# Start-up ordering between the Pool-made constants and TensorE's list transposes in a two-layer GNN kernel

A Trainium2 kernel in raw Bass, reviewed for correctness before it was run.

## The reference

~~~python
import numpy as np
import jax
import jax.numpy as jnp
def _softmax(x, axis=-1):
    return jax.nn.softmax(x, axis=axis)
def _gelu(x):
    return jax.nn.gelu(x, approximate=True)
def _silu(x):
    return jax.nn.silu(x)
def _sigmoid(x):
    return jax.nn.sigmoid(x)
def _layernorm(x, axis=-1, eps=1e-05):
    m = jnp.mean(x, axis=axis, keepdims=True)
    v = jnp.var(x, axis=axis, keepdims=True)
    return (x - m) / jnp.sqrt(v + eps)
def _scatter_add(tgt, idx, src, axis=0):
    return tgt.at[idx].add(src)
def _segment_sum(src, seg, n):
    return jax.ops.segment_sum(src, seg, n)
kernel_name = 'mk_gnn_resnorm_d2_gnn_r8_8e4340'
def setup_inputs(seed: int=0):
    np.random.seed(seed)
    _w = jnp.asarray
    def _rec_inputs():
        import jax
        import jax.numpy as jnp
        _gk = jax.random.key(seed)
        x = -0.0003713 + 1 * jax.random.normal(jax.random.fold_in(_gk, 1), (6250, 256), jnp.float32)
        _s = jax.random.randint(jax.random.fold_in(_gk, 2), (50000,), 0, 6250, jnp.int32)
        _d = jax.random.randint(jax.random.fold_in(_gk, 3), (50000,), 0, 6250, jnp.int32)
        _loop = jnp.arange(6250, dtype=jnp.int32)
        src = jnp.concatenate([_s, _d, _loop])
        dst = jnp.concatenate([_d, _s, _loop])
        _o = jnp.argsort(dst, stable=True)
        src = src[_o]
        dst = dst[_o]
        edge_attr_256 = 5.93493e-05 + 1.00006 * jax.random.normal(jax.random.fold_in(_gk, 11), (106250, 256), jnp.float32)
        return (x, src, dst, edge_attr_256)
    x, src, dst, edge_attr_256 = _rec_inputs()
    def _L0_gnn_setup():
        import jax, jax.numpy as jnp
        import numpy as np
        N, E, D = (6250, 37500, 256)
        BN_EPS = 1e-05
        def _bn(z, gamma, beta, mean, var):
            return (z - mean) * jax.lax.rsqrt(var + BN_EPS) * gamma + beta
        key = jax.random.key(seed)
        ks = jax.random.split(key, 8)
        s = 1.0 / np.sqrt(D)
        return {'x': jax.random.normal(ks[0], (N, D), dtype=jnp.float32), 'edge_index': jax.random.randint(ks[1], (2, E), 0, N, dtype=jnp.int64), 'edge_attr': jax.random.normal(ks[2], (E, D), dtype=jnp.float32), 'W1': jax.random.normal(ks[3], (D, D), dtype=jnp.float32) * s, 'b1': jnp.zeros((D,), jnp.float32), 'W2': jax.random.normal(ks[4], (D, D), dtype=jnp.float32) * s, 'b2': jnp.zeros((D,), jnp.float32), 'bn1_gamma': jnp.ones((D,), jnp.float32), 'bn1_beta': jnp.zeros((D,), jnp.float32), 'bn1_mean': jnp.zeros((D,), jnp.float32), 'bn1_var': jnp.ones((D,), jnp.float32), 'bn2_gamma': jnp.ones((D,), jnp.float32), 'bn2_beta': jnp.zeros((D,), jnp.float32), 'bn2_mean': jnp.zeros((D,), jnp.float32), 'bn2_var': jnp.ones((D,), jnp.float32)}
    _L0_gnn_all = _L0_gnn_setup()
    _L0_gnn_in = {k: v for k, v in _L0_gnn_all.items() if k in ('W1', 'b1', 'W2', 'b2', 'bn1_gamma', 'bn1_beta', 'bn1_mean', 'bn1_var', 'bn2_gamma', 'bn2_beta', 'bn2_mean', 'bn2_var')}
    del _L0_gnn_all
    def _L1_gnn_setup():
        import jax, jax.numpy as jnp
        import numpy as np
        N, E, D = (2500, 40000, 256)
        EPS = 1e-05
        def _layer_norm(x, gamma, beta):
            mu = jnp.mean(x, axis=-1, keepdims=True)
            var = jnp.mean(jnp.square(x - mu), axis=-1, keepdims=True)
            return (x - mu) * jax.lax.rsqrt(var + EPS) * gamma + beta
        key = jax.random.key(seed)
        ks = jax.random.split(key, 12)
        s = 1.0 / np.sqrt(D)
        s2 = 1.0 / np.sqrt(2 * D)
        return {'node_embeddings': jax.random.normal(ks[0], (N, D), jnp.float32), 'edge_index': jax.random.randint(ks[1], (2, E), 0, N, jnp.int64), 'edge_embeddings': jax.random.normal(ks[2], (E, D), jnp.float32), 'W1m': jax.random.uniform(ks[3], (D, D), jnp.float32, -s, s), 'b1m': jnp.zeros((D,), jnp.float32), 'W2m': jax.random.uniform(ks[4], (D, D), jnp.float32, -s, s), 'b2m': jnp.zeros((D,), jnp.float32), 'W1u': jax.random.uniform(ks[5], (D, 2 * D), jnp.float32, -s, s), 'b1u': jnp.zeros((2 * D,), jnp.float32), 'W2u': jax.random.uniform(ks[6], (2 * D, D), jnp.float32, -s2, s2), 'b2u': jnp.zeros((D,), jnp.float32), 'gamma': jnp.ones((D,), jnp.float32), 'beta': jnp.zeros((D,), jnp.float32)}
    _L1_gnn_all = _L1_gnn_setup()
    _L1_gnn_in = {k: v for k, v in _L1_gnn_all.items() if k in ('W1m', 'b1m', 'W2m', 'b2m', 'W1u', 'b1u', 'W2u', 'b2u', 'gamma', 'beta')}
    del _L1_gnn_all
    return {'x': x, 'src': src, 'dst': dst, 'edge_attr_256': edge_attr_256, 'L0_gnn_W1': _L0_gnn_in['W1'], 'L0_gnn_b1': _L0_gnn_in['b1'], 'L0_gnn_W2': _L0_gnn_in['W2'], 'L0_gnn_b2': _L0_gnn_in['b2'], 'L0_gnn_bn1_gamma': _L0_gnn_in['bn1_gamma'], 'L0_gnn_bn1_beta': _L0_gnn_in['bn1_beta'], 'L0_gnn_bn1_mean': _L0_gnn_in['bn1_mean'], 'L0_gnn_bn1_var': _L0_gnn_in['bn1_var'], 'L0_gnn_bn2_gamma': _L0_gnn_in['bn2_gamma'], 'L0_gnn_bn2_beta': _L0_gnn_in['bn2_beta'], 'L0_gnn_bn2_mean': _L0_gnn_in['bn2_mean'], 'L0_gnn_bn2_var': _L0_gnn_in['bn2_var'], 'L1_gnn_W1m': _L1_gnn_in['W1m'], 'L1_gnn_b1m': _L1_gnn_in['b1m'], 'L1_gnn_W2m': _L1_gnn_in['W2m'], 'L1_gnn_b2m': _L1_gnn_in['b2m'], 'L1_gnn_W1u': _L1_gnn_in['W1u'], 'L1_gnn_b1u': _L1_gnn_in['b1u'], 'L1_gnn_W2u': _L1_gnn_in['W2u'], 'L1_gnn_b2u': _L1_gnn_in['b2u'], 'L1_gnn_gamma': _L1_gnn_in['gamma'], 'L1_gnn_beta': _L1_gnn_in['beta']}
def reference(x, src, dst, edge_attr_256, L0_gnn_W1, L0_gnn_b1, L0_gnn_W2, L0_gnn_b2, L0_gnn_bn1_gamma, L0_gnn_bn1_beta, L0_gnn_bn1_mean, L0_gnn_bn1_var, L0_gnn_bn2_gamma, L0_gnn_bn2_beta, L0_gnn_bn2_mean, L0_gnn_bn2_var, L1_gnn_W1m, L1_gnn_b1m, L1_gnn_W2m, L1_gnn_b2m, L1_gnn_W1u, L1_gnn_b1u, L1_gnn_W2u, L1_gnn_b2u, L1_gnn_gamma, L1_gnn_beta):
    import jax
    import jax.numpy as jnp
    def _L0_gnn_ref(x, edge_index, edge_attr, W1, b1, W2, b2, bn1_gamma, bn1_beta, bn1_mean, bn1_var, bn2_gamma, bn2_beta, bn2_mean, bn2_var):
        import jax, jax.numpy as jnp
        import numpy as np
        N, E, D = (6250, 37500, 256)
        BN_EPS = 1e-05
        def _bn(z, gamma, beta, mean, var):
            return (z - mean) * jax.lax.rsqrt(var + BN_EPS) * gamma + beta
        src, dst = (edge_index[0], edge_index[1])
        msg = jax.nn.relu(x[src] + edge_attr)
        agg = jax.ops.segment_sum(msg, dst, num_segments=x.shape[0])
        conv_out = x + agg
        h = x + conv_out
        f = _bn(h, bn1_gamma, bn1_beta, bn1_mean, bn1_var)
        f = jax.nn.gelu(f @ W1.T + b1, approximate=False)
        f = f @ W2.T + b2
        return _bn(h + f, bn2_gamma, bn2_beta, bn2_mean, bn2_var)
    def _L1_gnn_ref(node_embeddings, edge_index, edge_embeddings, W1m, b1m, W2m, b2m, W1u, b1u, W2u, b2u, gamma, beta):
        import jax, jax.numpy as jnp
        import numpy as np
        N, E, D = (2500, 40000, 256)
        EPS = 1e-05
        def _layer_norm(x, gamma, beta):
            mu = jnp.mean(x, axis=-1, keepdims=True)
            var = jnp.mean(jnp.square(x - mu), axis=-1, keepdims=True)
            return (x - mu) * jax.lax.rsqrt(var + EPS) * gamma + beta
        src = edge_index[0]
        dst = edge_index[1]
        n = node_embeddings.shape[0]
        h = node_embeddings[src] + edge_embeddings
        h = jax.nn.gelu(h @ W1m + b1m, approximate=False)
        messages = h @ W2m + b2m
        agg = jax.ops.segment_sum(messages, dst, num_segments=n)
        deg = jax.ops.segment_sum(jnp.ones((dst.shape[0], 1), node_embeddings.dtype), dst, num_segments=n)
        agg = agg / jnp.maximum(deg, 1.0)
        u = jax.nn.gelu(agg @ W1u + b1u, approximate=False) @ W2u + b2u
        return _layer_norm(node_embeddings + u, gamma, beta)
    edge_index = jnp.stack([src, dst])
    x = _layernorm(x + _L0_gnn_ref(x, edge_index, edge_attr_256, L0_gnn_W1, L0_gnn_b1, L0_gnn_W2, L0_gnn_b2, L0_gnn_bn1_gamma, L0_gnn_bn1_beta, L0_gnn_bn1_mean, L0_gnn_bn1_var, L0_gnn_bn2_gamma, L0_gnn_bn2_beta, L0_gnn_bn2_mean, L0_gnn_bn2_var), axis=-1)
    x = _layernorm(x + _L1_gnn_ref(x, edge_index, edge_attr_256, L1_gnn_W1m, L1_gnn_b1m, L1_gnn_W2m, L1_gnn_b2m, L1_gnn_W1u, L1_gnn_b1u, L1_gnn_W2u, L1_gnn_b2u, L1_gnn_gamma, L1_gnn_beta), axis=-1)
    return x
_drawn_inputs = setup_inputs
def setup_inputs(seed=0):
    import zlib
    import numpy as np
    out = dict(_drawn_inputs(seed))
    spreads = {'L0_gnn_b1': (0.0, 0.8),
     'L0_gnn_b2': (0.0, 0.633),
     'L0_gnn_bn1_gamma': (1.0, 0.2),
     'L0_gnn_bn1_beta': (0.0, 0.8),
     'L0_gnn_bn1_mean': (0.0, 0.8),
     'L0_gnn_bn1_var': (1.0, 0.2),
     'L0_gnn_bn2_gamma': (1.0, 0.2),
     'L0_gnn_bn2_beta': (0.0, 0.789),
     'L0_gnn_bn2_mean': (0.0, 0.692),
     'L0_gnn_bn2_var': (1.0, 0.2),
     'L1_gnn_b1m': (0.0, 0.8),
     'L1_gnn_b2m': (0.0, 0.8),
     'L1_gnn_b1u': (0.0, 0.531),
     'L1_gnn_b2u': (0.0, 0.304),
     'L1_gnn_gamma': (1.0, 0.2),
     'L1_gnn_beta': (0.0, 0.1)}
    factors = {'L1_gnn_W1m': 4.119, 'L1_gnn_W2m': 2.903, 'L1_gnn_W1u': 2.812}
    for name, (base, spread) in spreads.items():
        noise = np.random.default_rng([zlib.crc32(name.encode()), seed]).standard_normal(out[name].shape)
        drawn = base * np.exp(spread * noise) if base else spread * noise
        out[name] = jnp.asarray(drawn.astype(out[name].dtype))
    for name, factor in factors.items():
        out[name] = (out[name] * factor).astype(out[name].dtype)
    return out
~~~

## The kernel before

This version failed with a data race:

~~~text
RaceCondition: Single-core race (core 0)
READ(ident) without proper synchronization with prior op WRITE(ident) which is Pool instruction #11, but this READ is only synchronized with Pool instructions through #9.
Prior Instruction I-5770 :  PL TensorScalarAffineSelect out=[dt.float32@ident_set:[[128, 128], [1, 128]]] in=[R[Pool_val_1065353216_5771], dt.float32@ident_set:[[128, 128], [1, 128]]] base=0 pattern=[[-1, 128]] channel_multiplier=1 compare_op=AluOpType.not_equal fill_value=nan  update:S[consts_made]++1
Current Instruction I-13915 :  PE Matmult wait:S[ends_ready]>=1 out=[dt.float32@bank0_set:[[512, 128], [1, 104]]] in=[dt.float32@ident_set:[[128, 104], [1, 104]], dt.float32@node_set:[[5632, 104], [8, 128]]] start_tensor_calc=True stop_tensor_calc=True is_transpose=True tile_size=(128, 128) tile_position=(0, 0) 
~~~

Parts that the change does not touch are left out, as marked.

~~~python
from collections import namedtuple
from contextlib import ExitStack
import numpy as np
import concourse.bass as bass
from concourse import mybir
ALU = mybir.AluOpType
ACT = mybir.ActivationFunctionType
AX_X = mybir.AxisListType.X
F32 = mybir.dt.float32
F32R = mybir.dt.float32r
I32 = mybir.dt.int32
P = 128
D = 256
KD = D // P
TILES = 8
PAIRS = TILES // 2
GROUP = TILES * P
WIN = 80
CHUNK = 242
BLK = 2
ROUND = 16
PER_ROUND = ROUND // PAIRS
ERING = 8
AHEAD = 3
ZBANKS = 4
EPS = 1e-5
OUTSIDE = -1.0e6
RSQRT_GUESS = 1597463007.0
VT = ["L0_b1", "L0_b2", "bn1_gamma", "bn1_beta", "bn1_mean", "bn1_var",
      "bn2_gamma", "bn2_beta", "bn2_mean", "bn2_var", "b2m", "b2u", "b1u_lo", "b1u_hi"]
VR = ["b1m", "gamma", "beta"]
A_AT, B_AT = 24, 30
STAGES_A = dict(xt=-10, xc=0, h=0, f=1, z1=2, d0=1, d1=2, d2=3, g=4, z2=5, t=7, u=8, uT=9, st=11, dev0=12, dev1=13,
                x1=14, x1T=15, xa=15, xb=16, x1Ts=17, xab=18, y0=18, y1=18, yr=20, y=22)
STAGES_B = dict(xa=0, xb=8, q=0, v0=3, g0=4, v1=7, g=8, w0=11, w1=12, r=13, dev0=16, dev1=17, t=20, s=21, ss=24,
                o=33, out=35)
DEV_A, DEV_B = 17, 17
ENDING = 80
NO = -10 ** 6
LAST_A = dict(
# ... lines 41 to 47 left out
LAST_B = dict(
# ... lines 49 to 53 left out
LAST_SUMS = 7
COPIES = (None, -16, -15, -11, -7, -3, 0)
TURNS = (-16, -12, -10, -7, -3, 1, 4)
ADDITIONS = (-16, -15, -13, -10, -6, -2, 1)
# ... lines 58 to 78 left out
def build(nc, x, xT, src, dst, edge, edgeT, w1T, w2T, w1m, w2mT, w1u, w2u, vt, vr, out):
    N = x.shape[0]
    E = edge.shape[0]
    full = E // GROUP
    G = -(-E // GROUP)
    M = G * PAIRS
    repeated = G * GROUP - E
    NW = -(-N // WIN)
    NPAD = N + WIN
    R = N // CHUNK
    ROUNDS = R + 1
    left = N - R * CHUNK
    C = R + 2
    H2 = w1u.shape[1]
    KH = H2 // P
    TURN = 512 - (KD + 1) * WIN
# ... lines 95 to 98 left out
    LOOP_A, LOOP_B = (3, ROUNDS - 1), (4, ROUNDS - 1)
    A_END, B_END = M + max(LAST_A["degrees"]), M + max(LAST_B["out"])
    LAST = C - 5
# ... lines 102 to 131 left out
    y_dram = nc.dram_tensor("y_scratch", [N, D], F32, kind="Internal").ap()
    xa_dram = nc.dram_tensor("xa_scratch", [N, D], F32, kind="Internal").ap()
    xb_dram = nc.dram_tensor("xb_scratch", [N, D], F32, kind="Internal").ap()
    z_dram = nc.dram_tensor("z_scratch", [G, P, AHEAD * D], F32, kind="Internal").ap()
    with ExitStack() as ctx:
        def sb(name, shape, dt=F32):
            return ctx.enter_context(nc.sbuf_tensor(name, shape, dt))
        def sem(name):
            return ctx.enter_context(nc.semaphore(name))
        def sems(name, n):
            return [sem(f"{name}{i}") for i in range(n)]
        bank = [ctx.enter_context(nc.psum_tensor(f"bank{i}", [P, 512], F32)) for i in range(8)]
# ... lines 144 to 150 left out
        with ExitStack() as first:
            def sb_first(name, shape):
                return first.enter_context(nc.sbuf_tensor(name, shape, F32))
# ... lines 154 to 244 left out
        src_first, ends_in = sem("src_first"), sems("ends_in", 2)
        consts_made = sem("consts_made")
        tiny = sem("tiny")
        win_ready, win_spread, extent_ready, counted, general_made = map(
# ... lines 249 to 434 left out
        def _(pool):
            def gather(table, sources, n):
                g, j = divmod(n, PAIRS)
                for t in range(2):
# ... lines 439 to 442 left out
                    ).then_inc(m_in[n % ROUND], 16)
            pool.iota(iota_i[:], pattern=[[1, WIN]], base=0, channel_multiplier=0).then_inc(consts_made, 1)
            pool.iota(place[:], pattern=[[1, 1]], base=0, channel_multiplier=1).then_inc(consts_made, 1)
            pool.memset(ident[:], 0.0).then_inc(consts_made, 1)
            pool.memset(eps[:], EPS).then_inc(consts_made, 1)
            pool.memset(root[:], -0.5).then_inc(consts_made, 1)
            pool.wait_ge(consts_made, 5)
            pool.affine_select(out=ident[:], in_=ident[:], compare_op=ALU.not_equal, fill=1.0, base=0,
                               pattern=[[-1, P]], channel_multiplier=1).then_inc(consts_made, 1)
            pool.wait_ge(src_first, 16)
            for n in range(2 * PAIRS):
# ... lines 454 to 490 left out
        def _(act):
            whole = full // 16 * 16
            for i, array in enumerate((dst, src)):
                for g0, g1 in ((0, whole), (whole, full)):
                    act.dma_start(ends_i[i][g0:g1, :], array[g0 * GROUP:g1 * GROUP].rearrange("(g e) -> g e", e=GROUP)
                                  ).then_inc(ends_in[i], 16)
                act.dma_start(ends_i[i][full:G, :], array[E - GROUP:E].rearrange("(a e) -> a e", a=1)
                              ).then_inc(ends_in[i], 16)
            act.dma_start(win_i[:, 0:full], dst[0:full * GROUP].rearrange("(a g e) -> a g e", a=1, e=GROUP)[:, :, 0],
                          allow_slow_non_contiguous=True).then_inc(win_in, 16)
            act.dma_start(win_i[:, full:G], dst[E - GROUP:E - GROUP + 1].rearrange("(a b) -> a b", a=1)
                          ).then_inc(win_in, 16)
            act.wait_ge(acc_zero, 1)
            act.copy(acc[:], zero[:].unsqueeze(2).broadcast_to([P, KD + 1, NPAD])).then_inc(acc_zero, 1)
            act.wait_ge(bn_made, 1)
            act.wait_ge(general_made, 1)
            is_general = act.value_load(general[0:1, 0:1], min_val=0, max_val=1)
            def keep_weights():
                act.wait_ge(w_fused, 1)
                for k in range(KD):
                    act.copy(wmu_sb[:, k, :], bank[2 + k][:]).then_inc(w_kept, 1)
            def keep_bias():
                act.wait_ge(w_fused, 2)
                act.copy(bmu_hi[:], bank[2][0:1, :]).then_inc(w_kept, 1)
            def node_a(i, s):
                for c in due_a("xc", i, s):
                    w, t = span(c)[1], tiles_a(c)
                    if ending(c):
                        act.wait_ge(xt_x_in, 16)
                        act.wait_ge(pair_summed, M - PAIRS)
                    else:
                        act.wait_ge(xt_in, 16 * c + 16)
                    if later(c):
                        act.wait_ge(a_u, c)
                    for k in range(KD):
                        last = act.activation(t.xc[:, k, 0:w], t.xt[:, k, 0:w], ACT.Identity, bias=bn_c[:, 1, k:k + 1])
                    last.then_inc(a_xc, 1)
                for c in due_a("f", i, s):
                    w, t = span(c)[1], tiles_a(c)
                    act.wait_ge(a_h, c + 1)
                    if later(c):
                        act.wait_ge(a_z1, c)
                    for k in range(KD):
                        last = act.activation(t.f[:, k, 0:w], t.h[:, k, 0:w], ACT.Identity,
                                              bias=bn_c[:, 0, k:k + 1], scale=bn_s[:, 0, k:k + 1])
                    last.then_inc(a_f, 1)
                for c in due_a("g", i, s):
                    w, t = span(c)[1], tiles_a(c)
                    act.wait_ge(a_z1, c + 1)
                    if later(c):
                        act.wait_ge(a_z2, c)
                    for k in range(KD):
                        last = act.activation(t.g[:, k, 0:w], node_bank(c, 0)[:, k * CHUNK:k * CHUNK + w], ACT.Gelu,
                                              bias=vec("L0_b1", k))
                    last.then_inc(a_g, 1)
                for c in due_a("x1", i, s):
                    (rows, blocks), t, m = rows_of(c), tiles_a(c), small(c)
                    act.wait_ge(a_rs, c + 1)
                    if later(c):
                        act.wait_ge(a_x1T, c)
                        act.wait_ge(a_xab, 2 * c)
                    for b in range(blocks):
                        last = act.activation(t.x1[0:rows, b, :], node_bank(c, 1)[0:rows, b * D:(b + 1) * D], ACT.Identity,
                                              bias=m.nb[0:rows, b:b + 1], scale=m.rs[0:rows, b:b + 1])
                    last.then_inc(a_x1, 1)
                for c in due_a("x1Ts", i, s):
                    w, t = span(c)[1], tiles_a(c)
                    act.wait_ge(a_x1T, c + 1)
                    if later(c):
                        act.wait_ge(a_y, c)
                    act.copy(t.x1T[:, :, 0:w],
                             node_bank(c, 1)[:, 0:KD * CHUNK].rearrange("p (k n) -> p k n", n=CHUNK)[:, :, 0:w]
                             ).then_inc(a_x1Ts, 1)
            def node_b(i, s):
                for half, (stage, made, done) in enumerate((("g0", b_v0, b_g0), ("g", b_v, b_g))):
                    for c in due_b(stage, i, s):
                        w, t = span(c)[1], tiles_b(c)
                        act.wait_ge(made, c + 1)
                        if later(c):
                            act.wait_ge(b_w, c)
                        for k in range(KD):
                            last = act.activation(t.g2[:, half, k, 0:w], v_bank(c, half)[:, k * CHUNK:k * CHUNK + w],
                                                  ACT.Gelu, bias=vec(("b1u_lo", "b1u_hi")[half], k))
                        last.then_inc(done, 1)
                for c in due_b("o", i, s):
                    (rows, blocks), t, m = rows_of(c), tiles_b(c), small(c)
                    act.wait_ge(b_nb, c + 1)
                    if later(c) and not apart_b(c):
                        act.wait_ge(o_out, 16 * c)
                    for b in range(blocks):
                        act_scale = m.rs[0:rows, blocks + b:blocks + b + 1]
                        last = act.activation(t.o[0:rows, b, :], t.s[0:rows, b, :], ACT.Identity,
                                              bias=m.nb[0:rows, b:b + 1], scale=act_scale)
                    last.then_inc(b_o, 1)
            def move_edges(i, s):
                act.wait_ge(e_in[s % ERING], e_used(i, s))
                if not (known(i) and ROUND * i + s < 2):
                    act.wait_ge(added, ROUND * i + s - 1)
                act.copy(e_bank(s)[:], e_all[:, s % ERING, :]).then_inc(e_moved, 1)
            def relu(i, s):
                act.wait_ge(added, ROUND * i + s + 1)
                act.activation(m_sb[s], m_sb[s], ACT.Relu).then_inc(act_made, 1)
            def keep_two(i, q):
                act.wait_ge(z_ahead0, PER_ROUND * i + q + 1)
                if not (known(i) and PER_ROUND * i + q < 2):
                    act.wait_ge(z_out[q % 2], 32 * i + 16 * (q // 2))
                act.copy(zc_sb[q % 2][:, 0:2 * D], ahead_bank[0][:]).then_inc(z_kept0, 1)
            def keep_third(i, q):
                act.wait_ge(z_ahead, PER_ROUND * i + q + 1)
                act.copy(zc_sb[q % 2][:, 2 * D:3 * D], ahead_bank[1][:, 0:D]).then_inc(z_kept, 1)
            def put_z(i, s, taken):
                act.wait_ge(e_in[s % ERING], e_used_again(i, s))
                if not (known(i) and ROUND * i + s < ZBANKS):
                    act.wait_ge(taken, ROUND * i + s - ZBANKS + 1)
                lo = D if s % PAIRS == 2 else 0
                if lo:
                    act.wait_ge(z_made, 3 * (PER_ROUND * i + s // PAIRS) + 3)
                act.copy(z_bank(s)[:, lo:2 * D], e_all[:, s % ERING, lo:2 * D]).then_inc(z_put, 1)
            def gelu(i, s):
                act.wait_ge(added, M + ROUND * i + s + 1)
                if not (known(i) and ROUND * i + s < ZBANKS):
                    act.wait_ge(pair_summed, M + ROUND * i + s - ZBANKS + 1)
                act.activation(m_hi[s % ZBANKS][:], z_bank(s)[:], ACT.Gelu).then_inc(act_high, 1)
                act.activation(z_bank(s)[:], z_bank(s)[:], ACT.Gelu).then_inc(act_made, 1)
            def copy_sums(first, i, q):
                h = PER_ROUND * i + q
                act.wait_ge(pair_summed, first + PAIRS * h + PAIRS)
                if not (known(h) and first == 0 and h < 2):
                    act.wait_ge(sum_turned, first // PAIRS + h - 1)
                act.copy(sum_n[q % 2][:], bank[q % 2][0:WIN, 0:D + 1]).then_inc(sum_copied, 1)
            def first_pass(i, s):
                if not known(i) or i * ROUND + s < M:
                    relu(i, s)
                after = (i, s + 2) if s + 2 < ROUND else (i + 1, s + 2 - ROUND)
                if not known(i) or ROUND * after[0] + after[1] < M:
                    move_edges(*after)
                q, j = divmod(s, PAIRS)
                if j == 3 and (not known(i) or PER_ROUND * i + q < G - 1):
                    keep_two(i, q)
                if known(i) and i * ROUND + s == M - 2:
                    keep_third(i, q)
                before = (i, q - 1) if q else (i - 1, PER_ROUND - 1)
                if j == 0 and (not known(i) or 0 <= PER_ROUND * before[0] + before[1] < G):
                    if not (known(i) and i * ROUND + s == M):
                        keep_third(*before)
                    copy_sums(0, *before)
                    if known(i) and i * ROUND + s == M:
                        keep_two(*before)
                if known(i) and i == 0:
                    if s == 8:
                        keep_weights()
                    if s == 11:
                        keep_bias()
                node_a(i, s)
            def second_pass(i, s):
                q, j = divmod(s, PAIRS)
                if not known(i) or i * ROUND + s < M:
                    if j == 1:
                        put_z(i, s + 1, act_low)
                    gelu(i, s)
                    if j == 1:
                        put_z(i, s + 2, act_low)
                before = (i, q - 2) if q >= 2 else (i - 1, q - 2 + PER_ROUND)
                if j == 0 and (not known(i) or 0 <= PER_ROUND * before[0] + before[1] < G - LAST_SUMS + 1):
                    copy_sums(M, *before)
                if last_group(COPIES, i, s):
                    copy_sums(M, *last_group(COPIES, i, s))
                node_b(i, s)
            def relu_general(i, q):
                for j in range(PAIRS):
                    move_edges(i, PAIRS * q + j)
                    relu(i, PAIRS * q + j)
                keep_two(i, q)
                keep_third(i, q)
            def gelu_general(i, q):
                for j in range(2, PAIRS):
                    put_z(i, PAIRS * q + j, gen_added)
                for j in range(PAIRS):
                    s = PAIRS * q + j
                    act.wait_ge(gen_added, ROUND * i + s + 1)
                    act.activation(m_sb[s], m_sb[s], ACT.Gelu).then_inc(act_made, 1)
            with act.If(is_general > 0):
                keep_weights()
                keep_bias()
                groups(act, relu_general, 1, ROUNDS)
                rounds(act, node_a, *LOOP_A, A_END)
                groups(act, gelu_general, 1, ROUNDS)
                rounds(act, node_b, *LOOP_B, B_END)
            with act.Else():
                move_edges(0, 0)
                move_edges(0, 1)
                rounds(act, first_pass, *LOOP_A, A_END)
                rounds(act, second_pass, *LOOP_B, B_END)
        @block.tensor
        def _(pe):
            def turn_ends(i, by_place, to):
                rows = ends_f[i].rearrange("g (p u) -> g u p" if by_place else "g (u p) -> g u p", u=TILES)
                for u in range(TILES):
                    last = pe.transpose(bank[to + u // 4][:, u % 4 * G:(u % 4 + 1) * G], rows[:, u, :], ident[0:G, 0:G])
                last.then_inc(lists_turned, 1)
            pe.wait_ge(consts_made, 4)
            pe.wait_ge(ends_ready, 1)
            turn_ends(0, True, 0)
            pe.wait_ge(extent_ready, 1)
            pe.matmul(bank[4][:, 0:1], ones[:], extent[:, 2:3], start=True, stop=True).then_inc(counted, 1)
            pe.wait_ge(ends_ready, 2)
            turn_ends(1, True, 2)
            turn_ends(0, False, 6)
            pe.wait_ge(lists_made, 1)
            turn_ends(1, False, 0)
            pe.wait_ge(lists_made, 4)
            pe.wait_ge(w1m_in, 16)
            is_general = pe.value_load(general[0:1, 0:1], min_val=0, max_val=1)
            def fuse_weights():
                pe.wait_ge(consts_in, 16 * 6)
                for i in range(KD):
                    for k in range(KD):
                        last = pe.matmul(bank[2 + i][:], w2mT_sb[:, k, i * P:(i + 1) * P], w1u_sb[:, k, :],
                                         start=(k == 0), stop=(k == KD - 1))
                last.then_inc(w_fused, 1)
            def fuse_bias():
                pe.wait_ge(vt_in, 16)
                pe.wait_ge(w_kept, KD)
                for k in range(KD):
                    pe.matmul(bank[2][0:1, :], vec("b2m", k), w1u_sb[:, k, :], start=(k == 0), stop=(k == KD - 1))
                pe.matmul(bank[3][:, 0:D], ones[0:1, :], b2u_row[:].rearrange("a k p -> a (k p)"), start=True, stop=True
                          ).then_inc(w_fused, 1)
            def dense(psum, weights, values, w):
                for i in range(KD):
                    for k in range(KD):
                        last = pe.matmul(psum[:, i * CHUNK:i * CHUNK + w], weights[:, k, i * P:(i + 1) * P],
                                         values[:, k, 0:w], start=(k == 0), stop=(k == KD - 1))
                return last
            def node_a(i, s):
                for c in due_a("z1", i, s):
                    pe.wait_ge(a_f, c + 1)
                    if ending(c):
                        if c == R:
                            pe.wait_ge(added, M - 1)
                        else:
                            pe.wait_ge(z_kept0, G)
                    elif later(c):
                        pe.wait_ge(a_t, c)
                    else:
                        pe.wait_ge(w_kept, KD + 3)
                    dense(node_bank(c, 0), w1T_sb, tiles_a(c).f, span(c)[1]).then_inc(a_z1, 1)
                for c in due_a("z2", i, s):
                    pe.wait_ge(a_g, c + 1)
                    dense(node_bank(c, 0), w2T_sb, tiles_a(c).g, span(c)[1]).then_inc(a_z2, 1)
                for c in due_a("uT", i, s):
                    rows, blocks = rows_of(c)
                    pe.wait_ge(a_u, c + 1)
                    if ending(c):
                        if c == R:
                            pe.wait_ge(added, M)
                        else:
                            pe.wait_ge(z_kept, G)
                    if later(c):
                        pe.wait_ge(a_yr, c)
                    for b in range(blocks):
                        for k in range(KD):
                            last = pe.transpose(node_bank(c, 1)[0:rows, b * D + k * P:b * D + (k + 1) * P],
                                                tiles_a(c).u[:, k, b * rows:(b + 1) * rows], ident[:])
                    last.then_inc(a_uT, 1)
                for c in due_a("x1T", i, s):
                    rows, blocks = rows_of(c)
                    if ending(c):
                        pe.wait_ge(x_x1, c - R + 1)
                    else:
                        pe.wait_ge(a_x1, c + 1)
                    for b in range(blocks):
                        for k in range(KD):
                            last = pe.transpose(node_bank(c, 1)[:, k * CHUNK + b * rows:k * CHUNK + (b + 1) * rows],
                                                tiles_a(c).x1[0:rows, b, k * P:(k + 1) * P], ident[0:rows, 0:rows])
                    last.then_inc(a_x1T, 1)
                for b in range(BLK):
                    for c in due_a(("y0", "y1")[b], i, s):
                        rows, blocks = rows_of(c)
                        pe.wait_ge(a_x1Ts, c + 1)
                        for k in range(KD):
                            last = pe.matmul(node_bank(c, 1)[0:rows, b * D:(b + 1) * D],
                                             tiles_a(c).x1T[:, k, b * rows:(b + 1) * rows],
                                             w1m_sb[:, k, :], start=(k == 0), stop=(k == KD - 1))
                        if b == blocks - 1:
                            last.then_inc(a_y, 1)
            def node_b(i, s):
                for half, (stage, made) in enumerate((("v0", b_v0), ("v1", b_v))):
                    for c in due_b(stage, i, s):
                        w, t = span(c)[1], tiles_b(c)
                        if half and not ending(c):
                            pe.wait_ge(b_g0, c + 1)
                        if not half:
                            pe.wait_ge(b_q, c + 1)
                            if later(c):
                                pe.wait_ge(b_r, c)
                        for f in range(KD):
                            psum = v_bank(c, half)[:, f * CHUNK:f * CHUNK + w]
                            m = slice((half * KD + f) * P, (half * KD + f + 1) * P)
                            for k in range(KD):
                                pe.matmul(psum, wmu_sb[:, k, m], t.q[:, k, 0:w], start=(k == 0), stop=False)
                            pe.matmul(psum, bmu_lo[:, m], t.some[:, 0:w], start=False, stop=False)
                            last = pe.matmul(psum, bmu_hi[:, m], t.some[:, 0:w], start=False, stop=True)
                        last.then_inc(made, 1)
                for b in range(BLK):
                    for c in due_b(("w0", "w1")[b], i, s):
                        rows, blocks = rows_of(c)
                        if b == 0:
                            pe.wait_ge(b_g, c + 1)
                            if known(c) and c == 0:
                                pe.wait_ge(w2u_in, 16)
                        for k in range(KH):
                            last = pe.matmul(w_bank(c)[0:rows, b * D:(b + 1) * D],
                                             tiles_b(c).g2[:, k // KD, k % KD, b * rows:(b + 1) * rows],
                                             w2u_sb[:, k, :], start=(k == 0), stop=(k == KH - 1))
                        if b == blocks - 1:
                            last.then_inc(b_w, 1)
            def turn_sums(psum, sums, degrees):
                for k in range(KD):
                    last = pe.matmul(psum[:, TURN + k * WIN:TURN + (k + 1) * WIN], sums[:, k * P:(k + 1) * P],
                                     ident[0:WIN, 0:WIN], start=True, stop=True, is_transpose=True, skip_group_check=True)
                if degrees:
                    last = pe.matmul(psum[:, TURN + KD * WIN:512], sums[:, D:D + 1].broadcast_to([WIN, P]),
                                     ident[0:WIN, 0:WIN], start=True, stop=True, skip_group_check=True)
                return last
            def tile_sums(psum, selection, slot, u):
                return pe.matmul(psum[:, 0:D + 1], selection[:, u, :].bitcast(F32), m_all[:, slot, u % 2, 0:D + 1],
                                 start=(u == 0), stop=(u == TILES - 1), skip_group_check=True)
            def sum_all_windows(h, q):
                pe.sem_inc(gen_go, 1)
                with pe.Fori(0, NW) as k:
                    n = h * NW + k
                    pe.wait_ge(gen_sel, n + 1)
                    pe.wait_ge(gen_acc, n + 1)
                    for u in range(TILES):
                        last = tile_sums(bank[0], sel[0], PAIRS * q + u // 2, u)
                    last.then_inc(gen_seg, 1)
                    pe.wait_ge(gen_copied, n + 1)
                    turn_sums(bank[0], sum_n[0], True).then_inc(gen_turned, 1)
                pe.wait_ge(gen_seg, (h + 1) * NW)
                pe.sem_inc(pair_summed, PAIRS)
            def ahead(i, q, a):
                if a == 0:
                    pe.wait_ge(ez_in[q % 2], ez_used(i, q))
                if a != 1 and not (known(i) and PER_ROUND * i + q < 1):
                    pe.wait_ge(z_kept if a else z_kept0, PER_ROUND * i + q)
                for k in range(KD):
                    last = pe.matmul(ahead_bank[a // 2][:, a % 2 * D:(a % 2 + 1) * D],
                                     ez_sb[q % 2][:, k, a * P:(a + 1) * P],
                                     w1m_sb[:, k, :], start=(k == 0), stop=(k == KD - 1))
                if a:
                    last.then_inc(z_ahead if a == AHEAD - 1 else z_ahead0, 1)
            def sums(i, s):
                q, j = divmod(s, PAIRS)
                g = PER_ROUND * i + q
                pe.wait_ge(act_made, ROUND * i + s + 1)
                if j == 0:
                    pe.wait_ge(sel_made, g + 1)
                    if not (known(g) and g < 2):
                        pe.wait_ge(acc_done, g - 1)
                for u in (2 * j, 2 * j + 1):
                    last = tile_sums(bank[q % 2], sel[q % 2], s, u)
                last.then_inc(pair_summed, 1)
            def turn_group(first, i, q):
                h = first + PER_ROUND * i + q
                pe.wait_ge(sum_copied, h + 1)
                if first:
                    pe.wait_ge(acc_done, h)
                turn_sums(bank[2 if first else q % 2], sum_n[q % 2], first == 0).then_inc(sum_turned, 1)
            def product(i, s, taken):
                pe.wait_ge(e_in[s % ERING], e_used_again(i, s))
                if not (known(i) and ROUND * i + s < ZBANKS):
                    pe.wait_ge(taken, ROUND * i + s - ZBANKS + 1)
                for t in range(2 if s % PAIRS < 2 else 1):
                    for k in range(KD):
                        last = pe.matmul(z_bank(s)[:, t * D:(t + 1) * D], eT_sb[s % ERING][:, k, t * P:(t + 1) * P],
                                         w1m_sb[:, k, :], start=(k == 0), stop=(k == KD - 1))
                last.then_inc(z_made, 1)
            def sums_split(i, s):
                q, j = divmod(s, PAIRS)
                h = G + PER_ROUND * i + q
                pe.wait_ge(act_low, ROUND * i + s + 1)
                if j == 0:
                    pe.wait_ge(sel_made, h + 1)
                    if known(h) and h < G + 2:
                        pe.wait_ge(acc_done, G)
                    else:
                        pe.wait_ge(sum_copied, h - 1)
                for t in range(2):
                    u = 2 * j + t
                    for part in (m_lo, m_hi):
                        last = pe.matmul(bank[q % 2][:, 0:D], sel[q % 2][:, u, :], part[s % ZBANKS][:, t * D:(t + 1) * D],
                                         start=(u == 0 and part is m_lo), stop=(u == TILES - 1 and part is m_hi),
                                         skip_group_check=True)
                last.then_inc(pair_summed, 1)
            def first_pass(i, s):
                q, j = divmod(s, PAIRS)
                if not known(i) or i * ROUND + s < M:
                    if known(i) and PER_ROUND * i + q == G - 1:
                        if j < 3:
                            ahead(i, q, (0, 2, 1)[j])
                    elif j != 1:
# ... lines 892 to 947 left out
        def _(dve):
# ... lines 949 to 994 left out
            dve.wait_ge(bn_made, 1)
            dve.wait_ge(consts_made, 4)
            dve.tensor_copy(iota[:], iota_i[:])
            link(dve.tensor_scalar(repeat[:], place[:], float(full), OUTSIDE, ALU.is_equal, ALU.mult))
# ... lines 999 to 1345 left out
def kernel(**inputs):
# ... lines 1347 to 1362 left out
    args = {k: nc.dram_tensor(f"in_{k}", v.shape, mybir.dt.from_np(v.dtype), kind="ExternalInput").ap()
            for k, v in arrays.items()}
    out = nc.dram_tensor("out", list(a["x"].shape), F32, kind="ExternalOutput").ap()
# ... lines 1366 to 1369 left out
~~~

## The change

Pool builds the kernel's small constants at start-up: two iotas, the identity matrix and two filled tiles, each counted on `consts_made`. TensorE needs the finished identity before it transposes the edge-end lists and, later, node rows and segment sums. The change has TensorE wait for the whole series of constants, the `affine_select` that writes the identity's diagonal included, which removes the reported race on `ident`.

~~~diff
--- before.py
+++ after.py
@@ -687,9 +687,9 @@
                 rows = ends_f[i].rearrange("g (p u) -> g u p" if by_place else "g (u p) -> g u p", u=TILES)
                 for u in range(TILES):
                     last = pe.transpose(bank[to + u // 4][:, u % 4 * G:(u % 4 + 1) * G], rows[:, u, :], ident[0:G, 0:G])
                 last.then_inc(lists_turned, 1)
-            pe.wait_ge(consts_made, 4)
+            pe.wait_ge(consts_made, 6)
             pe.wait_ge(ends_ready, 1)
             turn_ends(0, True, 0)
             pe.wait_ge(extent_ready, 1)
             pe.matmul(bank[4][:, 0:1], ones[:], extent[:, 2:3], start=True, stop=True).then_inc(counted, 1)
~~~

## The check

The check is the build for the chip, then a run in the instruction-level simulator with its race detector on. The run must end, and the outputs must be finite and agree with the reference within bounds. The ways it can end:

A. it passes
B. a data race: two accesses to the same memory (SBUF, PSUM or DRAM) that nothing orders, a PSUM bank conflict among them
C. a semaphore race: a wait that different increments can meet, or an increment or clear that is not ordered with a wait and can change what the wait sees
D. deadlock or hang: instructions wait on each other for ever, whether the build finds the cycle, the simulator stops, or the run times out
E. NaN or inf turns up in an output or on the way
F. wrong values: finite, but they differ from the reference by more than the check allows
G. a read of memory that was never written or still holds another tile's data, or an access out of bounds
H. the build refuses the kernel: no space, an operand or instruction that the hardware rules do not allow, or a check of the builder such as low-precision accumulation
I. the chip stops the program with an error

## The review, before the run

**Counts on `consts_made`.** The visible increments, all by Pool in program order, are:
- `iota_i`: 1
- `place`: 2
- `memset(ident)`: 3
- `memset(eps)`: 4
- `memset(root)`: 5
- `affine_select` on `ident`: 6

The old wait of 4 was met once `eps` was filled, two increments before the diagonal was written. That agrees with the tool's message, which places the missing write after the last Pool instruction that PE was ordered with. With 6, the wait cannot be met until the last write to `ident` completes. No visible instruction of another engine increments this semaphore, so the threshold has one meaning.

**Within Pool.** `affine_select` reads and rewrites `ident` in place. `pool.wait_ge(consts_made, 5)` stands before it and covers the zero fill at 3. The five earlier writes go to separate tiles, so they need no order among themselves. `not_equal` with pattern `[[-1, P]]` and `channel_multiplier=1` keeps zero where p - j is non-zero and fills 1.0 on the diagonal.

**Deadlock.** PE's new wait needs the Pool instruction behind `pool.wait_ge(consts_made, 5)`, which needs only Pool's own first five increments. Pool's wait on `src_first` comes after `affine_select`, so no load gates the sixth increment. No visible Pool wait on PE precedes it. The total is exactly 6, so the threshold is reachable.

**Other readers of `ident` on PE.** `turn_ends`, the `uT` and `x1T` transposes and `turn_sums` all follow the new wait in PE program order, in both arms of the `If`. One wait orders every read. No visible code writes `ident` again.

**The DVE wait.** `dve.wait_ge(consts_made, 4)` is unchanged. The visible reads after it are `iota_i` (1) and `place` (2), and both are covered. It also covers `eps`, but not `root` at 5.

The readers of `eps` and `root` are in omitted lines. If Pool reads them, its wait of 5 covers both. If DVE reads `root` after waiting on `lists_turned`, the new PE wait orders it through PE. A DVE or ACT read of `root` before any such chain would race. None is visible, and the ACT code shown reads neither tile.

**Shapes and banks at the first PE work.**
- E = 106250 gives G = 104, full = 103 and M = 416.
- `turn_ends` writes four blocks of 104 columns per bank, 416 of 512.
- The calls use banks 0 and 1, then 2 and 3, then 6 and 7. They return to 0 and 1 only after `lists_made` reaches 1.
- The count matmul uses bank 4.
- `ident[0:G, 0:G]` matches the 104-partition input rows.
- All G rows of `ends_i` are loaded: 0 to 96, 96 to 103, and the last from `array[E - GROUP:E]`. The 246 repeated edges are what `repeat` and `OUTSIDE` are for.

**Accumulation flags.** The Trainium skill's PSUM page says a first matmul clears the written-bits of the whole bank over its quadrants but keeps the data. `turn_sums` writes beside finished sums in the same bank and accumulates nothing across its own starts, so it is harmless. `tile_sums` starts once, at u = 0. In `dense` each column block finishes its k loop before the next block starts.

**Numerics.** The edit changes no value and no address. Previously PE could read an all-zero or half-written identity; it now reads the finished one. The later PE start is absorbed by semaphores.

**Least trusted place.** This is the omitted code that consumes `eps` and `root`, and more broadly everything after the first transpose. The earlier run stopped at PE's first use of `ident`, so that report clears nothing later. A second ordering fault, or an error in the hidden node stages, is the main remaining risk. The visible semaphore chains (`sum_copied`, `pair_summed`, `z_kept0`, `a_*`, `b_*`) look deliberate, and no violation was found in them.

Chances: A 75%, B 11%, C 2%, D 3%, E 2%, F 4%, G 1%, H 1%, I 1%.

Forecast: A

## The result

The version failed with a data race.

~~~text
RaceCondition: Single-core race (core 0)
WRITE(zc1) without proper synchronization with prior op READ(zc1) that updates z_out1 to 816, but this WRITE only waited on z_out1 >= 800. The prior op is SDMA packets on HWDGE queue of SP (qSPDynamicHW) engines 0,1,2,3,4,5,6,7,8,9,10,11,12,13,14,15 (#727 on engine 0).
Prior Instruction I-4440 :  SP DMACopy wait:S[z_kept]>=102 out=[dt.float32@z_scratch_set+9928704:[[768, 128], [1, 768]]] in=[dt.float32@zc1_set:[[768, 128], [1, 768]]] queue=qSPDynamicHW mode=Copy oob_is_err=True cce_op=AluOpType.bypass single_packet=False ant_dge_precooked=True  update:S[z_out1]+=16
Current Instruction I-13051 : ACT TensorCopy wait:S[z_ahead]>=104 out=[dt.float32@zc1_set+512:[[768, 128], [1, 256]]] in=[dt.float32@bank7_set:[[512, 128], [1, 256]]]  update:S[z_kept]++1
Prior Instruction Traceback:
  File
~~~

## The repair

A later version passed the same check. Against the failing version:

~~~diff
--- before.py
+++ after.py
@@ -538,18 +538,20 @@
                     w, t = span(c)[1], tiles_a(c)
                     act.wait_ge(a_z1, c + 1)
                     if later(c):
                         act.wait_ge(a_z2, c)
                     for k in range(KD):
                         last = act.activation(t.g[:, k, 0:w], node_bank(c, 0)[:, k * CHUNK:k * CHUNK + w], ACT.Gelu,
                                               bias=vec("L0_b1", k))
                     last.then_inc(a_g, 1)
                 for c in due_a("x1", i, s):
+                    if ending(c):
+                        continue
                     (rows, blocks), t, m = rows_of(c), tiles_a(c), small(c)
                     act.wait_ge(a_rs, c + 1)
                     if later(c):
                         act.wait_ge(a_x1T, c)
                         act.wait_ge(a_xab, 2 * c)
                     for b in range(blocks):
                         last = act.activation(t.x1[0:rows, b, :], node_bank(c, 1)[0:rows, b * D:(b + 1) * D], ACT.Identity,
                                               bias=m.nb[0:rows, b:b + 1], scale=m.rs[0:rows, b:b + 1])
                     last.then_inc(a_x1, 1)
@@ -622,18 +624,19 @@
                 if not known(i) or i * ROUND + s < M:
                     relu(i, s)
                 after = (i, s + 2) if s + 2 < ROUND else (i + 1, s + 2 - ROUND)
                 if not known(i) or ROUND * after[0] + after[1] < M:
                     move_edges(*after)
                 q, j = divmod(s, PAIRS)
                 if j == 3 and (not known(i) or PER_ROUND * i + q < G - 1):
                     keep_two(i, q)
                 if known(i) and i * ROUND + s == M - 2:
+                    act.wait_ge(z_out[q % 2], 32 * i + 16 * (q // 2))
                     keep_third(i, q)
                 before = (i, q - 1) if q else (i - 1, PER_ROUND - 1)
                 if j == 0 and (not known(i) or 0 <= PER_ROUND * before[0] + before[1] < G):
                     if not (known(i) and i * ROUND + s == M):
                         keep_third(*before)
                     copy_sums(0, *before)
                     if known(i) and i * ROUND + s == M:
                         keep_two(*before)
                 if known(i) and i == 0:
@@ -987,19 +990,19 @@
                     link(step)
             link(dve.tensor_tensor(bn_s[:, 0, :], bn_r[:, 0:KD], v["bn1_gamma"], ALU.mult))
             link(dve.tensor_tensor(bn_s[:, 1, :], bn_r[:, KD:2 * KD], v["bn2_gamma"], ALU.mult))
             link(dve.tensor_tensor(bn_t[:, 0, :], bn_s[:, 0, :], v["bn1_mean"], ALU.mult))
             link(dve.tensor_tensor(bn_c[:, 0, :], v["bn1_beta"], bn_t[:, 0, :], ALU.subtract))
             link(dve.tensor_tensor(bn_t[:, 1, :], v["L0_b2"], v["bn2_mean"], ALU.subtract))
             link(dve.tensor_tensor(bn_t[:, 1, :], bn_t[:, 1, :], bn_s[:, 1, :], ALU.mult))
             dve.tensor_tensor(bn_c[:, 1, :], bn_t[:, 1, :], v["bn2_beta"], ALU.add).then_inc(bn_made, 1)
             dve.wait_ge(bn_made, 1)
-            dve.wait_ge(consts_made, 4)
+            dve.wait_ge(consts_made, 6)
             dve.tensor_copy(iota[:], iota_i[:])
             link(dve.tensor_scalar(repeat[:], place[:], float(full), OUTSIDE, ALU.is_equal, ALU.mult))
             dve.wait_ge(ends_in[0], 48)
             link(dve.tensor_copy(ends_f[0], ends_i[0]))
             link(dve.tensor_copy(win_col[0:G, :], ends_f[0][:, 0:1]))
             link(dve.tensor_scalar(ends_f[0], ends_f[0], win_col[0:G, :], None, ALU.subtract))
             dve.tensor_reduce(extent[0:G, 0:1], ends_f[0], AX_X, ALU.min)
             link(dve.tensor_reduce(extent[0:G, 1:2], ends_f[0], AX_X, ALU.max))
             if repeated:
~~~

## Which parts matter

Each of these was run through the same check:

- only the part of the repair at lines 547 to 547 (from `(rows, blocks), t, m = rows_of(c), tiles_a(c), small(c)`) of the failing version: failed with a data race, as before
- only the part of the repair at lines 631 to 631 (from `keep_third(i, q)`) of the failing version: deadlocked ("DeadlockException: Deadlock detected! / simulate(): machine quiescent with 33 timeline(s) still parked — deadlock: /   core 0 I-13077: parked on SemWait { wait: SyncWait { sync_type: semaphore, id: 184, ant_name: Some("a_rs"), wait_mode: sem_ge_imm, wait_value: Some(26), wait_reg: None }, receive_overhead_ns: 8 }")
- only the part of the repair at lines 996 to 996 (from `dve.wait_ge(consts_made, 4)`) of the failing version: failed with a data race, as before
- the repair without its part at lines 547 to 547 (from `(rows, blocks), t, m = rows_of(c), tiles_a(c), small(c)`) of the failing version: deadlocked ("DeadlockException: Deadlock detected! / simulate(): machine quiescent with 33 timeline(s) still parked — deadlock: /   core 0 I-13077: parked on SemWait { wait: SyncWait { sync_type: semaphore, id: 184, ant_name: Some("a_rs"), wait_mode: sem_ge_imm, wait_value: Some(26), wait_reg: None }, receive_overhead_ns: 8 }")
- the repair without its part at lines 631 to 631 (from `keep_third(i, q)`) of the failing version: failed with a data race, as before
- the repair without its part at lines 996 to 996 (from `dve.wait_ge(consts_made, 4)`) of the failing version: passed the check

## Why

The race is on `zc_sb[1]`, in ACT's `first_pass`, not on anything the change touched. With E = 106250, G = 104 groups and M = 416 positions. The last group is 103, which is i = 25, q = 3.

**The usual order.** `zc_sb[q % 2]` is filled by `keep_two` (columns 0 to 511), then by `keep_third` (columns 512 to 767), and then stored by SP. The wait that protects the tile against the store of two groups earlier is only in `keep_two`: `act.wait_ge(z_out[q % 2], 32 * i + 16 * (q // 2))`. `keep_third` waits on `z_ahead` alone. For every group below 103, `keep_two` runs at j == 3 and `keep_third` at j == 0 of the next group, so the missing wait does no harm.

**The last group.** The condition `PER_ROUND * i + q < G - 1` shuts group 103 out of the j == 3 call. Its `keep_third` runs under `i * ROUND + s == M - 2`, position 414 (i = 25, s = 14). Its `keep_two` runs under `i * ROUND + s == M`, position 416. The order is reversed, so the `z_out[1]` wait comes after the write it should guard. PE reverses its order too: `(0, 2, 1)[j]` makes the third tile before the second.

**The message's numbers.**
- ACT's last wait on `z_out[1]` was in `keep_two` of group 101 (i = 25, q = 1): 32·25 + 0 = 800.
- The store at `z_scratch_set+9928704` is group 101, since 101·128·768 = 9928704. It is the 51st store of an odd group and brings `z_out1` to 51·16 = 816.
- Group 103's `keep_third` waits `z_ahead>=104` and writes `zc1_set+512`, inside the 768 columns that this store reads.
- The wait of group 103's `keep_two` would have been 32·25 + 16 = 816, two positions too late.

**The repair.** The added `act.wait_ge(z_out[q % 2], 32 * i + 16 * (q // 2))` before the early `keep_third` asks for exactly 816. The write is then ordered behind the store, which is a cure and not a silencing. Without this part the race stays. With it alone the race no longer stops the run.

**A second fault behind it.** With only that part the run deadlocks on `a_rs` at 26. R = 6250 // 242 = 25, so this is `act.wait_ge(a_rs, c + 1)` for c = 25 in ACT's `x1` stage. The parked instruction, I-13077, is numbered after the racing write, I-13051. PE's `x1T` stage shows that ending chunks take another path: `pe.wait_ge(x_x1, c - R + 1)`. ACT's `x1` loop had no such exception.

The added `if ending(c): continue` removes the wait, and the full repair passes. Both parts are therefore needed for a pass: one for the race, one for the deadlock. The skip alone still races.

The third part, DVE's `consts_made` wait raised from 4 to 6, has nothing to do with either fault: the repair without it passes.

**The change under review.** PE's wait of 6 did its own job. No report on `ident` came back, and the run got as far as ACT's position 414 of the first pass.

**Not settled.** The increments of `a_rs` are left out. The runs do not show whether nothing raises it to 26 or whether the one that would is itself held behind ACT.

## On a chip

It could do harm: if group 101's store is still reading when ACT writes columns 512 to 767, the third tile of that group in `z_scratch` can take values of group 103, and nothing in the code shown would report it. The code puts several positions of work between the two, so a store that ends early would hide it. The wait on `a_rs` stands in the failing version as well, so a run that got past the race would be expected to hang there, as the simulator did once the race was cured. This rests on the code and on the Trainium skill's DMA page, by which only the full semaphore count shows that a transfer is done; no chip run is shown.

## The review in hindsight

The review's work on `consts_made` was right, and it saw that the earlier report "clears nothing later". It then closed that risk too cheaply: "The visible semaphore chains (`sum_copied`, `pair_summed`, `z_kept0`, `a_*`, `b_*`) look deliberate, and no violation was found in them." `z_out` is not in that list, and the buffer `zc_sb` was never traced.

What was needed to suspect the race is printed, though SP's store is left out: `keep_two`'s own wait gives the count it needs. `keep_third` has no `z_out` wait and leans on `keep_two` running first. `first_pass` calls them the other way round for the last group, at M - 2 and at M. Counting `z_out[1]` for groups 101 and 103 gives 800 held against 816 needed.

A sign of the second fault was in sight too, though the increments of `a_rs` are left out: PE's `x1T` has an `ending(c)` branch that waits on `x_x1`, while ACT's `x1` stage, which waits on `a_rs`, has none. The suspicion was placed first on the omitted readers of `eps` and `root`, and only broadly on the later code; the repair passes with DVE's wait left at 4.

## What to carry to other kernels

When two functions fill one buffer and only the first carries the wait that frees it, check every call site for their order, above all the special cases of the last trip. Count the semaphore value held at the write against the one that the last reader's completion gives. When a run stopped at an early race, a fix of that race says nothing of the code behind it: here a second race and then a deadlock stood there. Compare the engines' special cases for ending tiles, since a branch on one side and none on the other can leave a wait that is never met.
